# Attention, top-2 capacity-limited expert routing, expert MLPs and layer norm

A Trainium2 kernel in raw Bass, and a series of changes to it. Each change is traced through the code, then its result is given.

The kernel runs four stages: `attention`, `route`, `experts` and `last_norm`, each programming the engines separately and ordering them with explicit semaphores. In `route`, the Scalar engine applies Gelu, the Tensor engine forms logits and sums counts across groups of tokens, and the Vector engine computes a destination slot for every token choice. The slot lists are then summed in `ps[0]` by matmuls over lots of 8 columns of choices: `lane_hot` (even rows from the Pool engine, odd rows from the Scalar engine) against `col_hot` from the Vector engine, in two-slot rings guarded by `listed`, `lane_even`, `lane_odd` and `col_ready`. In `experts`, the Pool engine gathers token rows by indirect DMA, the other engines run each expert's matmuls on operands split into upper and lower parts, and the Pool engine scatters the weighted outputs into `acc` by accumulating DMA. `last_norm` normalises the rows of `acc` over a ring of five buffers.

## The inputs

The reference program's inputs, by name, type and shape:

~~~text
L0_attn_x: float32 [4, 2048, 256]
L0_attn_wq: float32 [256, 256]
L0_attn_wk: float32 [256, 256]
L0_attn_wv: float32 [256, 256]
L0_attn_wo: float32 [256, 256]
L0_ffn_r1_w: float32 [128, 262]
L0_ffn_r1_b: float32 [128]
L0_ffn_r2_w: float32 [32, 128]
L0_ffn_w_up: float32 [32, 1024, 256]
L0_ffn_w_down: float32 [32, 256, 512]
L0_ffn_a_up: float32 [16, 256, 256]
L0_ffn_a_down: float32 [16, 256, 128]
~~~

## The kernel

This version passes the check below. Parts that the changes do not touch are left out, as marked.

~~~python
from contextlib import ExitStack
import numpy as np
import concourse.bass as bass
from concourse import mybir
P = 128
HEADS = 4
HD = 64
D = 256
HID = 128
NSTAT = 6
E = 32
TOPK = 2
GROUPS = 16
INTER = 512
A_INTER = 128
ADAPT_SCALE = 0.05
LN_EPS = 1e-5
SPARSE_EPS = 1e-6
MASKED = -1e30
DROPPED = float(1 << 20)
THETA = (
    0x3F800000, 0x3F93CFE5, 0x3FAAB0D4, 0x3FC51C50, 0x3FE39EA9, 0x40036CF5, 0x4017C496, 0x402F4244,
# ... lines 23 to 26 left out
ALU = mybir.AluOpType
ACT = mybir.ActivationFunctionType
AX = mybir.AxisListType
# ... lines 30 to 33 left out
def wait(eng, semaphore, value, passed):
    eng.wait_ge(semaphore, value)
    if not isinstance(value, int):
        eng.sem_inc(passed, 1)
ONE = 1
AHEAD = 4
PROBS_RING = 8
PT_RING = 4
CH = 512
def raw(ap):
    return ap.bitcast(F32)
ROUNDS = (
# ... lines 46 to 55 left out
SHORT_ROUNDS = (
# ... lines 57 to 63 left out
ASIDE = ("qt", "kt", "proj", "v")
# ... lines 65 to 108 left out
def attention(nc, dram, NB, NT, hpre):
    S = NT * P
    units, chunks, banks, products_at, early, late, aside, bank, former = attention_slots(NT)
    CHUNKS = len(chunks)
# ... lines 113 to 134 left out
    with ExitStack() as ctx:
        def sb(name, shape, dt=F32):
            return ctx.enter_context(nc.sbuf_tensor(name, shape, dt))
        def sem(name):
            return ctx.enter_context(nc.semaphore(name))
        s_ps = ctx.enter_context(nc.psum_tensor("scores_ps", [P, AHEAD, CH], F32))
        t_ps = ctx.enter_context(nc.psum_tensor("probs_t_ps", [P, 2, CH], F32))
        o_ps = ctx.enter_context(nc.psum_tensor("out_ps", [P, HEADS, HD], F32))
        m_ps = ctx.enter_context(nc.psum_tensor("misc_ps", [P, CH], F32))
# ... lines 144 to 223 left out
        def _(sp):
            sp.dma_start(w_raw[:, 0:W_O], dram["w_qkv"]).then_inc(weights_loaded, 16)
            def load_xt(b, t, r, used):
                if used is not None:
                    wait(sp, xt_split, used, sp_passed)
                sp.dma_start(x_t[:, r], dram["x_t"][b, t]).then_inc(xt_loaded[r], 16)
            for t in range(2):
                load_xt(0, t, t, None)
            sp.dma_start(cos_sin[:], dram["cos_sin"]).then_inc(weights_loaded, 16)
            sp.dma_start(w_raw[:, W_O:W_R1], dram["w_o"]).then_inc(weights_loaded, 16)
            sp.dma_start(w_raw[:, W_R1:W_R1S], dram["w_r1"]).then_inc(weights_loaded, 16)
            sp.dma_start(w_raw[0:NSTAT, W_R1S:W_END], dram["w_r1s"]).then_inc(weights_loaded, 16)
            with sp.Fori(1, NT // 2) as j:
                for r in range(2):
                    load_xt(0, 2 * j + r, r, 2 * j + r - 1)
            def store(i, s):
                m = NT * i + s
                r = s % 2
                wait(sp, x1_ready, m + 1, sp_passed)
                row = i * S + (NT - 1 - s) * P
                for to in ("x1", "acc"):
                    sp.dma_start(dram[to][bass.ds(row, P), :], x1[:, r, 0:D]).then_inc(x1_stored[r], 16)
            def body(i, more):
                for s in range(NT):
                    t = NT - 1 - s
                    if more:
                        load_xt(i + 1, t, s % 2, NT * (i + 1) + s - 1)
                    if s >= 2 or not is_first(i):
                        wait(sp, resid_done, ONE + NT * i + s - 1, sp_passed)
                    row = i * S + t * P
                    sp.dma_start(x_row[:, s % 2, :], dram["x"][bass.ds(row, P), :]).then_inc(xrow_loaded[s % 2], 16)
                    if s >= 2:
                        store(i, s - 2)
                    elif not is_first(i):
                        store(i - 1, NT - 2 + s)
            batches(sp, body)
            for s in (NT - 2, NT - 1):
                store(NB - 1, s)
            for r in range(2):
                sp.wait_ge(x1_stored[r], 32 * (NT // 2) * NB)
        @block.tensor
        def _(pe):
            for semaphore in (values_done, scores_ready, probs_turned, attn_turned, x1_turned, kt_turned):
                pe.sem_inc(semaphore, ONE)
            def three(out, parts_l, parts_r, start=True, stop=True):
                for n, (a, b) in enumerate(((0, 0), (0, 1), (1, 0))):
                    mm = pe.matmul(out, parts_l(a), parts_r(b), start=start and n == 0, stop=stop and n == 2)
                return mm
            def project(out, ring, cols):
                for c in range(2):
                    mm = three(out, lambda a: x_t_parts[:, ring, a, c, :], lambda b: w_qkv[:, b, c, cols],
                               start=c == 0, stop=c == 1)
                return mm
            def turn_heads(out, first):
                for h in range(HEADS):
                    mm = pe.transpose(out[:, h * P:(h + 1) * P],
# ... lines 280 to 282 left out
            pe.wait_ge(masks_set, 3)
            def first_project(n, r, start=False):
                pe.wait_ge(xt_split, n + 1)
                if not start:
# ... lines 287 to 303 left out
            def body(i, more):
                reads, users = ([], []), [None, None]
                def claim(user, k, semaphore, value, beside=None):
                    a = int((user, k) in aside)
                    if users[a] != beside or beside is None:
# ... lines 309 to 361 left out
                def step(kind, k, i, more):
# ... lines 363 to 395 left out
                    elif kind == "hidden" and k % 2:
# ... lines 397 to 401 left out
                        three(out, lambda a: w_r1s[:, a, :], lambda b: x1_ts[:, b].rearrange("p a b -> p (a b)"),
                              start=False).then_inc(hid_done, 1)
                pe.wait_ge(k_lower, ONE + NT * (i + 1))
                pe.wait_ge(v_copied, ONE + NT * (i + 1))
# ... lines 406 to 413 left out
        def _(act):
            for semaphore in (exp_done, hid_copied, qk_copied, v_copied, q_copied, probs_copied[1]):
                act.sem_inc(semaphore, ONE)
            def upper_xt(n, r, loaded, start=False):
                act.wait_ge(xt_loaded[r], loaded)
                if not start:
# ... lines 420 to 428 left out
            def copy_roped(n):
                act.wait_ge(roped_ready, n + 1)
                act.copy(roped[:, :, 1], roped[:, :, 0]).then_inc(roped_twice, 1)
            def copy_qt(out_ps, n, cols):
                act.wait_ge(qt_turned, n + 1)
                act.copy(q_t[:, :, cols], out_ps.rearrange("p (h d) -> p h d", h=HEADS)).then_inc(q_copied, 1)
            def copy_kt(out_ps, n, cols):
                act.wait_ge(kt_turned, ONE + n + 1)
                act.copy(k_st[:, :, cols], out_ps.rearrange("p (h d) -> p h d", h=HEADS)).then_inc(k_upper, 1)
            def first_project(n, r, t, start=False):
                if start:
                    act.wait_ge(qk_proj, 1)
# ... lines 441 to 443 left out
                copy_v(s_ps[:, 2 + r, 0:D], n, t)
            def first_turned(n, cols):
                copy_qt(t_ps[:, 0, :], n, cols)
                copy_kt(t_ps[:, 1, :], n, cols)
# ... lines 448 to 462 left out
            def body(i, more):
# ... lines 464 to 496 left out
                def step(kind, k, i, more):
# ... lines 498 to 518 left out
                    elif kind == "stats":
# ... lines 520 to 522 left out
                        act.activation(squares[:], row, ACT.Square, accum_out=powers_of[:, 1:2])
                        act.activation(absolute[:], row, ACT.Abs).then_inc(abs_ready, 1)
                    elif kind == "x1t_read":
                        act.wait_ge(x1_turned, ONE + m + 1)
# ... lines 527 to 529 left out
                    elif kind == "hidden_read" and k % 2:
                        act.wait_ge(hid_done, NT // 2 * i + k // 2 + 1)
                        act.copy(hpre[:, bass.ds((i * NT + t) * P, 2 * P)], m_ps[:, D:2 * D]).then_inc(hid_copied, 1)
                act.wait_ge(q_copied, ONE + NT * (i + 1))
                for s in range(2):
# ... lines 535 to 540 left out
        def _(dve):
            for semaphore in (attn_ready, resid_done, k_lower, probs_copied[0], sums_read, rope_mul):
                dve.sem_inc(semaphore, ONE)
            dve.memset(power[:, 0:1], -0.5).then_inc(consts_set, 1)
            dve.memset(power[:, 1:3], 0.5).then_inc(consts_set, 1)
# ... lines 546 to 555 left out
            dve.tensor_tensor(w_r1s[:, 1, :], src, raw(w_r1s[:, 0, :]), ALU.subtract).then_inc(weights_split, 1)
            def lower_k(out_ps, n, cols):
                dve.wait_ge(k_upper, n + 1)
                low = k_st[HD:P, :, cols]
# ... lines 560 to 574 left out
            def body(i, more):
# ... lines 576 to 600 left out
                def step(kind, k, i, more):
# ... lines 602 to 609 left out
                    elif kind == "norm":
                        dve.wait_ge(values_done, ONE + CHUNKS * i + first_chunk[HEADS * (k + 1)])
                        dve.wait_ge(attn_turned, ONE + m)
                        dve.tensor_tensor(attn[:].rearrange("p (h d) -> p h d", h=HEADS), o_ps[:],
                                          norm_by[:, r].to_broadcast([P, HEADS, HD]), ALU.mult).then_inc(attn_ready, 1)
                    elif kind == "ot_read":
                        dve.wait_ge(attn_upper, m + 1)
# ... lines 617 to 626 left out
                    elif kind == "ln":
# ... lines 628 to 630 left out
                        dve.drain()
                        dve.tensor_scalar(mean_var[:, 2:3], mean_var[:, 1:2], LN_EPS, None, ALU.add).then_inc(var_ready, 1)
                    elif kind == "x1":
                        dve.wait_ge(rstd_ready, m + 1)
# ... lines 635 to 686 left out
            def body(i, more):
                def split_q(s):
                    t = NT - 1 - s
                    wait(pool, q_upper, NT * i + s + 1, pool_passed)
                    pool.tensor_tensor(q_parts[:, s % 2, 1], q_t[:, :, t * P:(t + 1) * P], raw(q_parts[:, s % 2, 0]),
                                       ALU.subtract).then_inc(q_split, 1)
                def main(g):
                    pass
                def step(kind, k, i, more):
                    m, n, t = NT * i + k, NT * (i + 1) + k, NT - 1 - k
                    if kind == "q_split":
                        split_q(k)
                    elif kind == "xt" and more:
                        lower_xt(n, k % 2)
                    elif kind == "proj_read" and more and ("proj", k) not in aside:
                        wait(pool, qk_copied, ONE + n + 1, pool_passed)
                        wait(pool, kt_turned, ONE + n, pool_passed)
                        rope_products(pool, cos_sin, qk[:, k % 2], products, t).then_inc(rope_mul, 1)
                    elif kind == "rope" and more and ("proj", k) not in aside:
                        wait(pool, rope_mul, ONE + n + 1, pool_passed)
                        rope_sums(pool, products, roped).then_inc(roped_ready, 1)
                    elif kind == "ln":
                        wait(pool, var_ready, m + 1, pool_passed)
                        pool.tensor_tensor(rstd[:], mean_var[:, 2:3], power[:, 0:1], ALU.pow).then_inc(rstd_ready, 1)
                    elif kind == "stats":
                        wait(pool, moments_ready, m + 1, pool_passed)
                        wait(pool, abs_ready, m + 1, pool_passed)
                        pool.tensor_tensor(x1[:, k % 2, D + 1:D + 5:3], powers_of[:], power[:, 1:3], ALU.pow)\
                            .then_inc(stats_ready, 1)
                for s in range(2):
                    split_q(s)
                walk(i, more, main, step)
# ... lines 719 to 733 left out
def route(nc, dram, NTT, cap, hpre, slot_token, slot_weight, w_raw, w_loaded):
    G = P // E
    TG = NTT // G
    N = TG * P
    SL = slot_token.shape[2]
    COLS = E * SL
    BITS = 30
    LOT = 8
    LOTS = NTT * TOPK // LOT
    assert TG % 4 == 0 and NTT % 16 == 0 and N <= 4096
    with ExitStack() as ctx:
        def sb(name, shape, dt=F32):
            return ctx.enter_context(nc.sbuf_tensor(name, shape, dt))
        def sem(name):
            return ctx.enter_context(nc.semaphore(name))
        ps = [ctx.enter_context(nc.psum_tensor(f"route_ps{b}", [P, 512], F32)) for b in range(8)]
# ... lines 750 to 753 left out
        best1, best2, best_w, total = (sb(n, one) for n in ("best1", "best2", "best_w", "total"))
        gate = sb("gate", [P, TG, G, TOPK])
        dest, dest_hi, dest_lo = (sb(n, [P, TG, G, TOPK]) for n in ("dest", "dest_hi", "dest_lo"))
        dest_i, hi_i, lo_i = (sb(n, [P, TG, G, TOPK], I32) for n in ("dest_i", "hi_i", "lo_i"))
        token1 = sb("token1", one)
        rank_e = sb("rank_e", [P, E])
        w_r2 = sb("w_r2", [P, E])
        b_r1 = sb("b_r1", [P, 1])
        ident = sb("ident2", [P, P])
        same_e = sb("same_e", [P, P])
        before_g = sb("before_g", [P, P])
        lane_hot = sb("lane_hot", [P, 2, LOT, P])
        lane_off = sb("lane_off", [P, 2, P])
        lane_at = sb("lane_at", [P, 2, LOT])
        col_eq = sb("col_eq", [P, 2, LOT, COLS])
        col_hot = sb("col_hot", [P, 2, LOT, 2, COLS])
        unit = sb("unit", [P, 1])
        key_b = sb("key_b", [P, N], BF16)
        passed_b = sb("passed_b", [P, N], BF16)
        iota_p = sb("iota_p", [P, P])
        iota_c = sb("iota_c", [P, COLS])
        thr = sb("thr", [P, 1])
        cand = sb("cand", [P, 1])
        dropped = sb("dropped", [P, 1], I32)
        cnt = sb("cnt", [P, 4])
        cnt_r = sb("cnt_r", [P, 2], F32R)
        same_r = sb("same_r", [P, P], F32R)
        need = sb("need", [P, 1])
        offset = sb("offset", [P, 1])
        base_e = sb("base_e", [P, 1])
        base_i = sb("base_i", [P, 1], I32)
        empty = sb("empty", [P, COLS])
        tok_f = sb("tok_f", [P, COLS])
        loaded, consts, cleared = sem("route_loaded"), sem("route_consts"), sem("route_cleared")
        gelu_done, logits_done, shifted, exped = sem("gelu_done"), sem("logits_done"), sem("shifted"), sem("exped")
        key_ready, key_turned, key_copied = sem("key_ready"), sem("key_turned"), sem("key_copied")
        counted, summed = sem("counted"), sem("summed")
        slots_ready, slots_turned = sem("slots_ready"), sem("slots_turned")
        dest_ready, lane_copied, lane_even, lane_odd = sem("dest_ready"), sem("lane_copied"), sem("lane_even"), sem("lane_odd")
        col_ready, listed = sem("col_ready"), sem("listed")
        LISTED, ODD = 2, LOT // 2 + 1
        def at(tensor, n, width=1):
            return tensor[:].rearrange("p a b c -> p (a b c)")[:, bass.ds(n, width)]
        pool_passed, sp_passed = sem("pool_passed_b"), sem("sp_passed_b")
        block = ctx.enter_context(nc.Block())
        @block.sync
        def _(sp):
            sp.dma_start(w_r2[:], dram["w_r2"]).then_inc(loaded, 16)
            sp.dma_start(b_r1[:], dram["b_r1"]).then_inc(loaded, 16)
            for e in range(2):
                load_weights(sp, dram, w_raw, w_loaded, e, 0, e)
        @block.gpsimd
        def _(pool):
            pool.memset(ident[:], 0.0).then_inc(cleared, 1)
            pool.memset(same_e[:], 0.0).then_inc(cleared, 1)
            pool.memset(before_g[:], 0.0).then_inc(cleared, 1)
            wait(pool, cleared, 3, pool_passed)
            pool.affine_select(out=ident[:], in_=ident[:], compare_op=ALU.not_equal, fill=1.0, base=0,
                               pattern=[[-1, P]], channel_multiplier=1).then_inc(consts, 1)
            pool.iota(iota_p[:], [[1, P]], base=0, channel_multiplier=0,
                      allow_small_or_imprecise_dtypes=True).then_inc(consts, 1)
            pool.iota(iota_c[:], [[1, COLS]], base=0, channel_multiplier=0,
                      allow_small_or_imprecise_dtypes=True).then_inc(consts, 1)
            pool.iota(rank_e[:], [[-1, E]], base=E, channel_multiplier=0,
                      allow_small_or_imprecise_dtypes=True).then_inc(consts, 1)
            pool.iota(token1[:], [[P, TG], [N, G]], base=1, channel_multiplier=1,
                      allow_small_or_imprecise_dtypes=True).then_inc(consts, 1)
            pool.iota(base_i[:], [[0, 1]], base=0, channel_multiplier=1).then_inc(consts, 1)
            n = 3
            for m, ds_ in ((same_e, range(1 - G, G)), (before_g, range(1, G))):
                for d in ds_:
                    wait(pool, cleared, n, pool_passed)
                    pool.affine_select(out=m[:], in_=m[:], compare_op=ALU.not_equal, fill=1.0, base=-d * E,
                                       pattern=[[1, P]], channel_multiplier=-1).then_inc(cleared, 1)
                    n += 1
            pool.sem_inc(lane_copied, ONE)
            wait(pool, dest_ready, 1, pool_passed)
            def lanes(b, r):
                wait(pool, listed, LISTED + b - 1, pool_passed)
                wait(pool, lane_odd, ODD + (LOT // 2) * (b - 1), pool_passed)
                pool.tensor_copy(lane_at[:, r], at(dest_lo, LOT * b, LOT)).then_inc(lane_copied, 1)
                wait(pool, lane_copied, ONE + b + 1, pool_passed)
                for n in range(0, LOT, 2):
                    pool.tensor_scalar(lane_hot[:, r, n, :], iota_p[:], lane_at[:, r, n:n + 1], None, ALU.is_equal)\
                        .then_inc(lane_even, 1)
            with pool.Fori(0, LOTS // 2) as j:
                for r in range(2):
                    lanes(2 * j + r, r)
        CLEARED = 3 + (2 * G - 1) + (G - 1)
        @block.scalar
        def _(act):
            act.wait_ge(loaded, 32)
            for b in range(NTT // 16):
                for g in range(G):
                    part = hpre[:, (g * TG + 4 * b) * P:(g * TG + 4 * b + 4) * P]
                    act.activation(part, part, ACT.Gelu, bias=b_r1[:]).then_inc(gelu_done, 1)
            act.sem_inc(lane_odd, ODD)
            act.wait_ge(shifted, NTT // 16)
            flat = prob[:].rearrange("p a b c -> p (a b c)")
            act.activation(flat, flat, ACT.Exp).then_inc(exped, 1)
            def lanes(b, r):
                act.wait_ge(lane_copied, ONE + b + 1)
                act.wait_ge(listed, LISTED + b - 1)
                for n in range(1, LOT, 2):
                    h = n // 2 % 2
                    act.activation(lane_off[:, h], iota_p[:], ACT.Abs, scale=-1.0, bias=lane_at[:, r, n:n + 1])
                    act.drain()
                    act.activation(lane_hot[:, r, n, :], lane_off[:, h], ACT.Relu, scale=-1.0, bias=unit[:])\
                       .then_inc(lane_odd, 1)
            with act.Fori(0, LOTS // 2) as j:
                for r in range(2):
                    lanes(2 * j + r, r)
        @block.tensor
        def _(pe):
            pe.wait_ge(loaded, 32)
            for b in range(NTT // 16):
                pe.wait_ge(gelu_done, G * (b + 1))
                for a in range(16):
                    q = 16 * b + a
                    tile = (q % G) * TG + q // G
                    mm = pe.matmul(ps[b][:, a * E:(a + 1) * E], hpre[:, tile * P:(tile + 1) * P], w_r2[:],
                                   start=True, stop=True)
                mm.then_inc(logits_done, 1)
            pe.wait_ge(consts, 1)
            pe.wait_ge(key_ready, 1)
            for j in range(TG):
                mm = pe.transpose(ps[4 + j // 4][:, (j % 4) * P:(j % 4 + 1) * P],
                                  routed[:, j].rearrange("p g e -> p (g e)"), ident[:])
                if j % 4 == 3:
                    mm.then_inc(key_turned, 1)
            pe.wait_ge(cleared, CLEARED)
            with pe.Fori(0, BITS) as i:
                pe.wait_ge(counted, i + 1)
                pe.matmul(ps[0][:, 0:2], same_r[:], cnt_r[:], start=True, stop=True).then_inc(summed, 1)
            for n, (m, c) in enumerate(((same_e, 1), (before_g, 2), (before_g, 3))):
                pe.wait_ge(counted, BITS + 1 + n)
                pe.matmul(ps[1 + n][:, 0:1], m[:], cnt[:, c:c + 1], start=True, stop=True).then_inc(summed, 1)
            pe.wait_ge(slots_ready, 1)
            for j in range(TG):
                mm = pe.transpose(ps[4 + j // 4][:, (j % 4) * P:(j % 4 + 1) * P], count[:, j * P:(j + 1) * P], ident[:])
            mm.then_inc(slots_turned, 1)
            def lists(b, r, first=False, last=False):
                pe.wait_ge(col_ready, b + 1)
                for n in range(LOT):
                    if n % 2:
                        pe.wait_ge(lane_odd, ODD + LOT // 2 * b + n // 2 + 1)
                    else:
                        pe.wait_ge(lane_even, LOT // 2 * b + n // 2 + 1)
                    mm = pe.matmul(ps[0][:, 0:2 * COLS], lane_hot[:, r, n, :], col_hot[:, r, n].rearrange("p a b -> p (a b)"),
                                   start=first and n == 0, stop=last and n == LOT - 1, skip_group_check=True)
                mm.then_inc(listed, 1)
            pe.sem_inc(listed, LISTED)
            lists(0, 0, first=True)
            lists(1, 1)
            with pe.Fori(1, LOTS // 2 - 1) as j:
                for r in range(2):
                    lists(2 * j + r, r)
            lists(LOTS - 2, 0)
            lists(LOTS - 1, 1, last=True)
        @block.vector
        def _(dve):
            def bc(x):
                return x[:].rearrange("p a b -> p (a b)").unsqueeze(2).to_broadcast([P, NTT, E])
            def rows(x):
                return x[:].rearrange("p a b c -> p (a b) c")
            m1 = best1[:].rearrange("p a b -> p (a b)")
            for b in range(NTT // 16):
                dve.wait_ge(logits_done, b + 1)
                logits = ps[b][:].rearrange("p (a e) -> p a e", e=E)
                dve.tensor_reduce(m1[:, 16 * b:16 * (b + 1)], logits, AX.X, ALU.max)
                dve.drain()
                dve.tensor_tensor(rows(prob)[:, 16 * b:16 * (b + 1), :], logits,
                                  m1[:, 16 * b:16 * (b + 1)].unsqueeze(2).to_broadcast([P, 16, E]),
                                  ALU.subtract).then_inc(shifted, 1)
            dve.wait_ge(exped, 1)
# ... lines 929 to 1015 left out
            dve.drain()
            dve.scalar_tensor_tensor(offset[:], base_e[:], float(SL * P), ps[3][:, 0:1], ALU.mult, ALU.add)
            dve.drain()
            dve.scalar_tensor_tensor(count[:], count[:], offset[:], above[:], ALU.add, ALU.mult).then_inc(slots_ready, 1)
            dve.wait_ge(slots_turned, 1)
            for c in range(TG // 4):
                dve.tensor_copy(rows(prob)[:, 16 * c:16 * (c + 1), :], ps[4 + c][:].rearrange("p (a e) -> p a e", e=E))
            dve.drain()
            for k, hit in enumerate((hit1, hit2)):
                dve.tensor_tensor(rows(work), rows(hit), rows(prob), ALU.mult)
                dve.drain()
                dve.tensor_reduce(dest[:, :, :, k], work[:], AX.X, ALU.add)
                dve.drain()
            dve.tensor_scalar(dest_i[:], dest[:], -1.0, None, ALU.add)
            dve.drain()
            dve.tensor_scalar(hi_i[:], dest_i[:], 7, None, ALU.arith_shift_right)
            dve.tensor_scalar(lo_i[:], dest_i[:], P - 1, None, ALU.bitwise_and)
            dve.drain()
            dve.tensor_copy(dest_hi[:], hi_i[:])
            dve.tensor_copy(dest_lo[:], lo_i[:]).then_inc(dest_ready, 1)
            dve.drain()
            def columns(b, r):
                full_lot = [P, LOT // TOPK, TOPK, COLS]
                eq = col_eq[:, r].rearrange("p (q k) c -> p q k c", k=TOPK)
                cols = iota_c[:].unsqueeze(1).to_broadcast([P, LOT, COLS])
                dve.tensor_tensor(col_eq[:, r], cols, at(dest_hi, LOT * b, LOT).unsqueeze(2).to_broadcast([P, LOT, COLS]),
                                  ALU.is_equal)
                dve.drain()
                dve.wait_ge(listed, LISTED + b - 1)
                q = LOT // TOPK
                tok = token1[:].rearrange("p a b -> p (a b)")[:, bass.ds(q * b, q)]
                dve.tensor_tensor(col_hot[:, r, :, 0, :].rearrange("p (q k) c -> p q k c", k=TOPK), eq,
                                  tok.unsqueeze(2).unsqueeze(3).to_broadcast(full_lot), ALU.mult)
                dve.tensor_tensor(col_hot[:, r, :, 1, :], col_eq[:, r],
                                  at(gate, LOT * b, LOT).unsqueeze(2).to_broadcast([P, LOT, COLS]), ALU.mult)\
                   .then_inc(col_ready, 1)
            with dve.Fori(0, LOTS // 2) as j:
                for r in range(2):
                    columns(2 * j + r, r)
            dve.wait_ge(listed, LISTED + LOTS)
            dve.tensor_scalar(empty[:], ps[0][:, 0:COLS], 0.0, DROPPED, ALU.is_equal, ALU.mult)
            dve.tensor_copy(slot_weight[:].rearrange("p a b -> p (a b)"), ps[0][:, COLS:2 * COLS])
            dve.drain()
            dve.scalar_tensor_tensor(tok_f[:], ps[0][:, 0:COLS], -1.0, empty[:], ALU.add, ALU.add)
            dve.drain()
            dve.tensor_copy(slot_token[:].rearrange("p a b -> p (a b)"), tok_f[:])
UP = 2 * 2 * INTER
DOWN = INTER // P * D
AUP = 2 * 2 * A_INTER
ADOWN = D
W = UP + DOWN + AUP + ADOWN
def load_weights(sp, dram, w_raw, w_loaded, e, group, r):
    sp.dma_start(w_raw[:, r, 0:UP + DOWN], dram["w_expert"][e]).then_inc(w_loaded[r], 16)
    sp.dma_start(w_raw[:, r, UP + DOWN:], dram["w_adapter"][group]).then_inc(w_loaded[r], 16)
def experts(nc, dram, T, cap, slot_token, slot_weight, w_raw, w_loaded):
    SL = slot_token.shape[2]
    slots = [min(P, cap - t * P) for t in range(SL)]
    PAIRS = INTER // P + 1
    PART = W // PAIRS
    assert W % PAIRS == 0 and SL >= 2
    with ExitStack() as ctx:
        def sb(name, shape, dt=F32):
            return ctx.enter_context(nc.sbuf_tensor(name, shape, dt))
        def sem(name):
            return ctx.enter_context(nc.semaphore(name))
        up_ps = ctx.enter_context(nc.psum_tensor("up_ps", [P, 2, 2, 512], F32))
        y_ps = ctx.enter_context(nc.psum_tensor("y_ps", [P, 2, 512], F32))
        x_ps = ctx.enter_context(nc.psum_tensor("x_ps", [P, 2, 512], F32))
# ... lines 1084 to 1104 left out
        block = ctx.enter_context(nc.Block())
        def pairs_of_experts(eng, body):
            for r in range(2):
                body(r, r, first=True, last=False)
            with eng.Fori(1, E // 2 - 1) as i:
                for r in range(2):
                    body(2 * i + r, r, first=False, last=False)
            for r in range(2):
                body(E - 2 + r, r, first=False, last=r == 1)
        def ring(e, r):
            return (e - r) // 2
        def lists(tensor, e):
            return tensor[:, bass.ds(e, 1), :].rearrange("p a b -> p (a b)")
        @block.sync
        def _(sp):
            with sp.Fori(1, E // 2) as i:
                for r in range(2):
                    wait(sp, w_split, PAIRS * (2 * i + r - 1), sp_passed)
                    load_weights(sp, dram, w_raw, w_loaded, 2 * i + r, i, r)
        @block.gpsimd
        def _(pool):
            pool.memset(ident[:], 0.0).then_inc(cleared, 1)
            pool.memset(rows[:], 0.0).then_inc(cleared, 1)
            wait(pool, cleared, 2, pool_passed)
            pool.affine_select(out=ident[:], in_=ident[:], compare_op=ALU.not_equal, fill=1.0, base=0,
                               pattern=[[-1, P]], channel_multiplier=1).then_inc(ident_set, 1)
            def gather(e, r, free):
                if free:
                    wait(pool, xe_turned, e - 1, pool_passed)
                    wait(pool, gathered[r], 16 * SL * ring(e, r), pool_passed)
                pool.tensor_copy(token_in[:, r, :], lists(slot_token, e)).then_inc(listed_in, 1)
                wait(pool, listed_in, e + 1, pool_passed)
                for t, n in enumerate(slots):
                    pool.indirect_dma_start(
                        out=rows[0:n, r, t, :], out_offset=None, in_=dram["x1"],
                        in_offset=bass.IndirectOffsetOnAxis(ap=token_in[0:n, r, t:t + 1], axis=0),
                        bounds_check=T - 1, oob_is_err=False).then_inc(gathered[r], 16)
            def stage(e, r, free):
                if free:
                    wait(pool, scattered, 16 * SL * (e - 1), pool_passed)
                    wait(pool, out_ready, SL * (e - 1), pool_passed)
                pool.tensor_copy(token[:, r, :], lists(slot_token, e)).then_inc(staged, 1)
                pool.tensor_copy(weight[:, r, :], lists(slot_weight, e)).then_inc(staged, 1)
            def scatter(e, r):
                wait(pool, staged, 2 * e + 2, pool_passed)
                wait(pool, scattered, 16 * SL * e, pool_passed)
                for t, n in enumerate(slots):
                    wait(pool, out_ready, SL * e + t + 1, pool_passed)
                    pool.indirect_dma_start(
                        out=dram["acc"], out_offset=bass.IndirectOffsetOnAxis(ap=token[0:n, r, t:t + 1], axis=0),
                        in_=out[0:n, r, t, :], in_offset=None, bounds_check=T - 1, oob_is_err=False,
                        compute_op=ALU.add).then_inc(scattered, 16)
            def body(e, r, first, ahead):
                if ahead:
                    gather(e + 2, r, True)
                stage(e, r, not first)
                scatter(e, r)
            for r in range(2):
                gather(r, r, False)
            for r in range(2):
                body(r, r, first=True, ahead=True)
            with pool.Fori(1, E // 2 - 1) as i:
                for r in range(2):
                    body(2 * i + r, r, first=False, ahead=True)
            for r in range(2):
                body(E - 2 + r, r, first=False, ahead=False)
            wait(pool, scattered, 16 * SL * E, pool_passed)
        @block.tensor
        def _(pe):
            pe.wait_ge(ident_set, 1)
            def turn(e, r):
                pe.wait_ge(gathered[r], 16 * SL * (ring(e, r) + 1))
                pe.wait_ge(xe_split, e)
                for c in range(2):
                    for t, n in enumerate(slots):
                        mm = pe.transpose(x_ps[:, c, t * P:t * P + n], rows[0:n, r, t, c * P:(c + 1) * P], ident[0:n, 0:n])
                mm.then_inc(xe_turned, 1)
            def passes(o, left, right, start, stop):
# ... lines 1183 to 1185 left out
            def up(e, r):
                pe.wait_ge(w_split, PAIRS * (e + 1))
                pe.wait_ge(xe_split, e + 1)
                for p in range(PAIRS):
                    ring_p = (PAIRS * r + p) % 2
                    if not isinstance(e, int) or PAIRS * e + p >= 2:
                        pe.wait_ge(h_done, PAIRS * e + p - 1)
                    for half in range(2):
# ... lines 1194 to 1201 left out
            def down(e, r):
# ... lines 1203 to 1208 left out
                for t, p in order:
# ... lines 1210 to 1213 left out
                    if p == PAIRS - 1:
                        mm.then_inc(down_done, 1)
            def body(e, r, first, last):
                up(e, r)
                if not last:
                    turn(e + 1, 1 - r)
                down(e, r)
            turn(0, 0)
            pairs_of_experts(pe, body)
        def columns(tensor, p):
            return tensor[:, p * PART:(p + 1) * PART]
        @block.scalar
        def _(act):
            def upper_w(e, r, p):
                act.copy(columns(w[:, r, 0], p), columns(w_raw[:, r], p)).then_inc(w_upper, 1)
            def upper_x(e):
                act.wait_ge(xe_turned, e + 1)
                act.copy(x_t[:, 0], x_ps[:, :, 0:cap]).then_inc(xe_upper, 1)
            act.wait_ge(w_loaded[0], 32)
            for p in range(PAIRS):
                upper_w(0, 0, p)
            upper_x(0)
            def body(e, r, first, last):
                if not last:
                    act.wait_ge(w_loaded[1 - r], 32 * (ring(e + 1, 1 - r) + 1))
                    act.wait_ge(down_done, SL * e)
                for p in range(PAIRS):
                    ring_p = (PAIRS * r + p) % 2
                    act.wait_ge(pair_done, PAIRS * e + p + 1)
                    if not isinstance(e, int) or PAIRS * e + p >= 2:
                        act.wait_ge(h_done, PAIRS * e + p - 1)
                    act.activation(silu[:, ring_p], up_ps[:, ring_p, 0, 0:cap], ACT.Silu).then_inc(silu_done, 1)
                    if not last:
                        upper_w(e + 1, 1 - r, p)
                    act.wait_ge(h_done, PAIRS * e + p + 1)
                    act.copy(h_parts[:, 0, p, 0:cap], h[:, ring_p]).then_inc(h_upper, 1)
                if not last:
                    upper_x(e + 1)
                for t, n in enumerate(slots):
                    act.wait_ge(down_done, SL * e + t + 1)
                    if t == 0:
                        if not first:
                            act.wait_ge(scattered, 16 * SL * (e - 1))
                        act.wait_ge(staged, 2 * e + 2)
                    act.activation(out[0:n, r, t, :], y_ps[0:n, t % 2, 0:D], ACT.Copy,
                                   scale=weight[0:n, r, t:t + 1]).then_inc(out_ready, 1)
            pairs_of_experts(act, body)
        @block.vector
        def _(dve):
            dve.memset(raw(h_parts[:, :, :, cap:]), 0.0)
            def lower_w(e, r, p):
                dve.wait_ge(w_upper, PAIRS * e + p + 1)
                dve.tensor_tensor(columns(w[:, r, 1], p), columns(w_raw[:, r], p), columns(raw(w[:, r, 0]), p),
                                  ALU.subtract).then_inc(w_split, 1)
            def lower_x(e):
                dve.wait_ge(xe_upper, e + 1)
                dve.tensor_tensor(x_t[:, 1], x_ps[:, :, 0:cap], raw(x_t[:, 0]), ALU.subtract).then_inc(xe_split, 1)
            for p in range(PAIRS):
                lower_w(0, 0, p)
            lower_x(0)
            def body(e, r, first, last):
                for p in range(PAIRS):
                    ring_p = (PAIRS * r + p) % 2
                    dve.wait_ge(silu_done, PAIRS * e + p + 1)
                    if not isinstance(e, int) or PAIRS * e + p >= 2:
                        dve.wait_ge(h_split, PAIRS * e + p - 1)
                    factor = 1.0 if p < PAIRS - 1 else ADAPT_SCALE
                    dve.scalar_tensor_tensor(h[:, ring_p], silu[:, ring_p], factor, up_ps[:, ring_p, 1, 0:cap],
                                             ALU.mult, ALU.mult).then_inc(h_done, 1)
                    if not last:
                        lower_w(e + 1, 1 - r, p)
                    dve.wait_ge(h_upper, PAIRS * e + p + 1)
                    dve.tensor_tensor(h_parts[:, 1, p, 0:cap], h[:, ring_p], raw(h_parts[:, 0, p, 0:cap]),
                                      ALU.subtract).then_inc(h_split, 1)
                if not last:
                    lower_x(e + 1)
            pairs_of_experts(dve, body)
def last_norm(nc, acc, out, NTT):
    A = 4
    RING = 5
    N = NTT // A
    src, dst = (x.rearrange("(n a p) d -> n p a d", a=A, p=P) for x in (acc, out))
    assert N >= RING
    with ExitStack() as ctx:
        def sb(name, shape, dt=F32):
            return ctx.enter_context(nc.sbuf_tensor(name, shape, dt))
        def sem(name):
            return ctx.enter_context(nc.semaphore(name))
# ... lines 1302 to 1316 left out
        def _(sp):
            def store(n):
                wait(sp, normed, n + 1, sp_passed)
                sp.dma_start(dst[n], y[:, n % RING]).then_inc(stored[n % RING], 16)
            for n in range(N):
                if n >= RING:
                    store(n - RING)
                sp.dma_start(x[:, n % RING], src[n]).then_inc(loaded[n % RING], 16)
            for n in range(N - RING, N):
                store(n)
            for r in range(RING):
                sp.wait_ge(stored[r], 16 * len(range(r, N, RING)))
        @block.gpsimd
        def _(pool):
            pool.memset(power[:], -0.5).then_inc(power_set, 1)
            wait(pool, power_set, 1, pool_passed)
            for n in range(N):
                wait(pool, var_ready, n + 1, pool_passed)
                pool.tensor_tensor(rstd[:, n % RING], var[:, n % RING], power[:], ALU.pow).then_inc(rstd_ready, 1)
        @block.scalar
        def _(act):
            for n in range(N):
                r = n % RING
                act.wait_ge(shift_ready, n + 1)
                if n >= RING:
                    act.wait_ge(stored[r], 16 * (n // RING))
                for a in range(A):
                    ins = act.activation(y[:, r, a], x[:, r, a], ACT.Identity, scale=rstd[:, r, a:a + 1],
                                         bias=shift[:, r, a:a + 1])
                ins.then_inc(normed, 1)
        @block.vector
        def _(dve):
            def moments(n):
                r = n % RING
                dve.wait_ge(loaded[r], 16 * (n // RING + 1))
                for a in range(A):
                    dve.bn_stats(stats[:, n % 2, a], x[:, r, a])
                dve.drain()
                for a in range(A):
                    dve.bn_aggr(mean_var[:, r, a], stats[:, n % 2, a])
                dve.drain()
                dve.tensor_scalar(var[:, r].unsqueeze(2), mean_var[:, r, :, 1:2], LN_EPS, None, ALU.add).then_inc(var_ready, 1)
            def shifts(n):
                r = n % RING
                dve.wait_ge(rstd_ready, n + 1)
                dve.scalar_tensor_tensor(shift[:, r].unsqueeze(2), mean_var[:, r, :, 0:1], -1.0, rstd[:, r].unsqueeze(2),
                                         ALU.mult, ALU.mult).then_inc(shift_ready, 1)
            for n in range(N + 1):
                if n < N:
                    moments(n)
                if n:
                    shifts(n - 1)
def build(nc, dram, out, NB, NT):
    NTT = NB * NT
    T = NTT * P
    cap = 5 * T // (4 * E)
    SL = -(-cap // P)
    for name in ("x1", "acc"):
        dram[name] = nc.dram_tensor(f"{name}_rows", (T, D), F32).ap()
    with ExitStack() as ctx:
        slot_token = ctx.enter_context(nc.sbuf_tensor("slot_token", [P, E, SL], I32))
        slot_weight = ctx.enter_context(nc.sbuf_tensor("slot_weight", [P, E, SL], F32))
        w_loaded = [ctx.enter_context(nc.semaphore(f"w_loaded{r}")) for r in range(2)]
        hpre = ctx.enter_context(nc.sbuf_tensor("hpre", [P, T], F32))
        attention(nc, dram, NB, NT, hpre)
        w_raw = ctx.enter_context(nc.sbuf_tensor("w_raw", [P, 2, W], F32))
# ... lines 1383 to 1393 left out
def kernel(**inputs):
# ... lines 1395 to 1398 left out
    NB, S, _ = x.shape
    NT = S // P
# ... lines 1401 to 1417 left out
    dram = {k[3:]: nc.dram_tensor(k, v.shape, F32, kind="ExternalInput").ap() for k, v in arrays.items()}
    out = nc.dram_tensor("out_rows_dram", (NB * S, D), F32, kind="ExternalOutput").ap()
# ... lines 1420 to 1423 left out
~~~

## The check

Each version is built for the chip and then run in the instruction-level simulator with its race detector on. The run must end, and the outputs must be finite and agree with the reference within bounds. A version can fail by a data race (a PSUM bank conflict among them), a semaphore race, a deadlock, NaN or inf, wrong values, a read of memory that it has not written, or a refusal by the build. The simulator fills memory that was never written with NaN and refuses most reads of bytes that still belong to an earlier tile.

## Change 1, to the kernel above

~~~diff
--- before.py
+++ after.py
@@ -764,8 +764,6 @@
         before_g = sb("before_g", [P, P])
         lane_hot = sb("lane_hot", [P, 2, LOT, P])
         lane_off = sb("lane_off", [P, 2, P])
-        lane_at = sb("lane_at", [P, 2, LOT])
-        col_eq = sb("col_eq", [P, 2, LOT, COLS])
         col_hot = sb("col_hot", [P, 2, LOT, 2, COLS])
         unit = sb("unit", [P, 1])
         key_b = sb("key_b", [P, N], BF16)
@@ -826,19 +824,6 @@
                     pool.affine_select(out=m[:], in_=m[:], compare_op=ALU.not_equal, fill=1.0, base=-d * E,
                                        pattern=[[1, P]], channel_multiplier=-1).then_inc(cleared, 1)
                     n += 1
-            pool.sem_inc(lane_copied, ONE)
-            wait(pool, dest_ready, 1, pool_passed)
-            def lanes(b, r):
-                wait(pool, listed, LISTED + b - 1, pool_passed)
-                wait(pool, lane_odd, ODD + (LOT // 2) * (b - 1), pool_passed)
-                pool.tensor_copy(lane_at[:, r], at(dest_lo, LOT * b, LOT)).then_inc(lane_copied, 1)
-                wait(pool, lane_copied, ONE + b + 1, pool_passed)
-                for n in range(0, LOT, 2):
-                    pool.tensor_scalar(lane_hot[:, r, n, :], iota_p[:], lane_at[:, r, n:n + 1], None, ALU.is_equal)\
-                        .then_inc(lane_even, 1)
-            with pool.Fori(0, LOTS // 2) as j:
-                for r in range(2):
-                    lanes(2 * j + r, r)
         CLEARED = 3 + (2 * G - 1) + (G - 1)
         @block.scalar
         def _(act):
@@ -847,22 +832,20 @@
                 for g in range(G):
                     part = hpre[:, (g * TG + 4 * b) * P:(g * TG + 4 * b + 4) * P]
                     act.activation(part, part, ACT.Gelu, bias=b_r1[:]).then_inc(gelu_done, 1)
-            act.sem_inc(lane_odd, ODD)
             act.wait_ge(shifted, NTT // 16)
             flat = prob[:].rearrange("p a b c -> p (a b c)")
             act.activation(flat, flat, ACT.Exp).then_inc(exped, 1)
-            def lanes(b, r):
-                act.wait_ge(lane_copied, ONE + b + 1)
-                act.wait_ge(listed, LISTED + b - 1)
+            act.wait_ge(dest_ready, 1)
+            for b in range(LOTS):
+                r = b % 2
+                if b >= 2:
+                    act.wait_ge(listed, b - 1)
                 for n in range(1, LOT, 2):
                     h = n // 2 % 2
-                    act.activation(lane_off[:, h], iota_p[:], ACT.Abs, scale=-1.0, bias=lane_at[:, r, n:n + 1])
+                    act.activation(lane_off[:, h], iota_p[:], ACT.Abs, scale=-1.0, bias=at(dest_lo, LOT * b + n))
                     act.drain()
                     act.activation(lane_hot[:, r, n, :], lane_off[:, h], ACT.Relu, scale=-1.0, bias=unit[:])\
                        .then_inc(lane_odd, 1)
-            with act.Fori(0, LOTS // 2) as j:
-                for r in range(2):
-                    lanes(2 * j + r, r)
         @block.tensor
         def _(pe):
             pe.wait_ge(loaded, 32)
@@ -892,24 +875,15 @@
             for j in range(TG):
                 mm = pe.transpose(ps[4 + j // 4][:, (j % 4) * P:(j % 4 + 1) * P], count[:, j * P:(j + 1) * P], ident[:])
             mm.then_inc(slots_turned, 1)
-            def lists(b, r, first=False, last=False):
-                pe.wait_ge(col_ready, b + 1)
+            for b in range(LOTS):
+                r = b % 2
                 for n in range(LOT):
+                    pe.wait_ge(col_ready, LOT * b + n + 1)
                     if n % 2:
-                        pe.wait_ge(lane_odd, ODD + LOT // 2 * b + n // 2 + 1)
-                    else:
-                        pe.wait_ge(lane_even, LOT // 2 * b + n // 2 + 1)
+                        pe.wait_ge(lane_odd, LOT // 2 * b + n // 2 + 1)
                     mm = pe.matmul(ps[0][:, 0:2 * COLS], lane_hot[:, r, n, :], col_hot[:, r, n].rearrange("p a b -> p (a b)"),
-                                   start=first and n == 0, stop=last and n == LOT - 1, skip_group_check=True)
+                                   start=b == 0 and n == 0, stop=b == LOTS - 1 and n == LOT - 1, skip_group_check=True)
                 mm.then_inc(listed, 1)
-            pe.sem_inc(listed, LISTED)
-            lists(0, 0, first=True)
-            lists(1, 1)
-            with pe.Fori(1, LOTS // 2 - 1) as j:
-                for r in range(2):
-                    lists(2 * j + r, r)
-            lists(LOTS - 2, 0)
-            lists(LOTS - 1, 1, last=True)
         @block.vector
         def _(dve):
             def bc(x):
@@ -1034,25 +1008,20 @@
             dve.tensor_copy(dest_hi[:], hi_i[:])
             dve.tensor_copy(dest_lo[:], lo_i[:]).then_inc(dest_ready, 1)
             dve.drain()
-            def columns(b, r):
-                full_lot = [P, LOT // TOPK, TOPK, COLS]
-                eq = col_eq[:, r].rearrange("p (q k) c -> p q k c", k=TOPK)
-                cols = iota_c[:].unsqueeze(1).to_broadcast([P, LOT, COLS])
-                dve.tensor_tensor(col_eq[:, r], cols, at(dest_hi, LOT * b, LOT).unsqueeze(2).to_broadcast([P, LOT, COLS]),
-                                  ALU.is_equal)
-                dve.drain()
-                dve.wait_ge(listed, LISTED + b - 1)
-                q = LOT // TOPK
-                tok = token1[:].rearrange("p a b -> p (a b)")[:, bass.ds(q * b, q)]
-                dve.tensor_tensor(col_hot[:, r, :, 0, :].rearrange("p (q k) c -> p q k c", k=TOPK), eq,
-                                  tok.unsqueeze(2).unsqueeze(3).to_broadcast(full_lot), ALU.mult)
-                dve.tensor_tensor(col_hot[:, r, :, 1, :], col_eq[:, r],
-                                  at(gate, LOT * b, LOT).unsqueeze(2).to_broadcast([P, LOT, COLS]), ALU.mult)\
-                   .then_inc(col_ready, 1)
-            with dve.Fori(0, LOTS // 2) as j:
-                for r in range(2):
-                    columns(2 * j + r, r)
-            dve.wait_ge(listed, LISTED + LOTS)
+            token = token1[:].rearrange("p a b -> p (a b)")
+            for b in range(LOTS):
+                r = b % 2
+                if b >= 2:
+                    dve.wait_ge(listed, b - 1)
+                for n in range(LOT):
+                    k = LOT * b + n
+                    if n % 2 == 0:
+                        dve.tensor_scalar(lane_hot[:, r, n, :], iota_p[:], at(dest_lo, k), None, ALU.is_equal)
+                    dve.tensor_scalar(col_hot[:, r, n, 0, :], iota_c[:], at(dest_hi, k), token[:, k // TOPK:k // TOPK + 1],
+                                      ALU.is_equal, ALU.mult)
+                    dve.tensor_scalar(col_hot[:, r, n, 1, :], iota_c[:], at(dest_hi, k), at(gate, k),
+                                      ALU.is_equal, ALU.mult).then_inc(col_ready, 1)
+            dve.wait_ge(listed, LOTS)
             dve.tensor_scalar(empty[:], ps[0][:, 0:COLS], 0.0, DROPPED, ALU.is_equal, ALU.mult)
             dve.tensor_copy(slot_weight[:].rearrange("p a b -> p (a b)"), ps[0][:, COLS:2 * COLS])
             dve.drain()
~~~

The slot-listing loops of `route` are unrolled, the Pool engine's share is dropped, and the Vector engine builds the even `lane_hot` rows and both `col_hot` halves straight from `dest_lo` and `dest_hi`. Two things are to be checked: whether the rebased counts of `listed`, `lane_odd` and `col_ready` order every write and read of the two-slot rings, and whether `iota_p` is complete before the Scalar engine reads it.

`listed` now starts at 0 and gains 1 on the last matmul of each lot. Both writers place `wait_ge(listed, b - 1)` before lot b from b = 2 on, and slot `r = b % 2` last served lot b - 2. Matmuls complete in program order (the Trainium skill, TensorE page), so no row is overwritten unread. In the other direction, `lane_odd` gains 4 a lot and is awaited at 4b + 1 to 4b + 4. `col_ready` gains one a row, on the last Vector write of that row; the even `lane_hot` write stands ahead of it in a strict FIFO queue. `dve.wait_ge(listed, LOTS)` needs every lot.

`iota_p` precedes the ten affine selects that take `cleared` from 3 to 13, which is `CLEARED` at G = 4. A Pool instruction completes once all eight cores finish it, and each core takes its shares in order (GPSIMD page). The Tensor engine awaits `CLEARED` before raising `slots_turned`, the Vector engine awaits `slots_turned` before `dest_ready`, and the Scalar engine awaits `dest_ready`. `iota_p` is complete at its first read there.

Verdict: it passes the check.

Result: the version passed the check.

## Change 2, on top of change 1

~~~diff
--- before.py
+++ after.py
@@ -764,6 +764,8 @@
         before_g = sb("before_g", [P, P])
         lane_hot = sb("lane_hot", [P, 2, LOT, P])
         lane_off = sb("lane_off", [P, 2, P])
+        lane_at = sb("lane_at", [P, 2, LOT])
+        col_eq = sb("col_eq", [P, 2, LOT, COLS])
         col_hot = sb("col_hot", [P, 2, LOT, 2, COLS])
         unit = sb("unit", [P, 1])
         key_b = sb("key_b", [P, N], BF16)
@@ -824,6 +826,19 @@
                     pool.affine_select(out=m[:], in_=m[:], compare_op=ALU.not_equal, fill=1.0, base=-d * E,
                                        pattern=[[1, P]], channel_multiplier=-1).then_inc(cleared, 1)
                     n += 1
+            pool.sem_inc(lane_copied, ONE)
+            wait(pool, dest_ready, 1, pool_passed)
+            def lanes(b, r):
+                wait(pool, listed, LISTED + b - 1, pool_passed)
+                wait(pool, lane_odd, ODD + (LOT // 2) * (b - 1), pool_passed)
+                pool.tensor_copy(lane_at[:, r], at(dest_lo, LOT * b, LOT)).then_inc(lane_copied, 1)
+                wait(pool, lane_copied, ONE + b + 1, pool_passed)
+                for n in range(0, LOT, 2):
+                    pool.tensor_scalar(lane_hot[:, r, n, :], iota_p[:], lane_at[:, r, n:n + 1], None, ALU.is_equal)\
+                        .then_inc(lane_even, 1)
+            with pool.Fori(0, LOTS // 2) as j:
+                for r in range(2):
+                    lanes(2 * j + r, r)
         CLEARED = 3 + (2 * G - 1) + (G - 1)
         @block.scalar
         def _(act):
@@ -832,20 +847,22 @@
                 for g in range(G):
                     part = hpre[:, (g * TG + 4 * b) * P:(g * TG + 4 * b + 4) * P]
                     act.activation(part, part, ACT.Gelu, bias=b_r1[:]).then_inc(gelu_done, 1)
+            act.sem_inc(lane_odd, ODD)
             act.wait_ge(shifted, NTT // 16)
             flat = prob[:].rearrange("p a b c -> p (a b c)")
             act.activation(flat, flat, ACT.Exp).then_inc(exped, 1)
-            act.wait_ge(dest_ready, 1)
-            for b in range(LOTS):
-                r = b % 2
-                if b >= 2:
-                    act.wait_ge(listed, b - 1)
+            def lanes(b, r):
+                act.wait_ge(lane_copied, ONE + b + 1)
+                act.wait_ge(listed, LISTED + b - 1)
                 for n in range(1, LOT, 2):
                     h = n // 2 % 2
-                    act.activation(lane_off[:, h], iota_p[:], ACT.Abs, scale=-1.0, bias=at(dest_lo, LOT * b + n))
+                    act.activation(lane_off[:, h], iota_p[:], ACT.Abs, scale=-1.0, bias=lane_at[:, r, n:n + 1])
                     act.drain()
                     act.activation(lane_hot[:, r, n, :], lane_off[:, h], ACT.Relu, scale=-1.0, bias=unit[:])\
                        .then_inc(lane_odd, 1)
+            with act.Fori(0, LOTS // 2) as j:
+                for r in range(2):
+                    lanes(2 * j + r, r)
         @block.tensor
         def _(pe):
             pe.wait_ge(loaded, 32)
~~~

The Pool and Scalar `lanes` loops return with `lane_at` and `col_eq`, while the Tensor and Vector engines keep their unrolled loops. Two things are to be checked: whether the starting values and thresholds of `listed` and `lane_odd` agree between the engines that raise them and those that wait, and whether each even row of `lane_hot` has a single writer ordered against the matmul that reads it.

`act.sem_inc(lane_odd, ODD)` gives `lane_odd` 5 in one step, ahead of the `lanes` loop. The Tensor engine still waits at `LOT // 2 * b + n // 2 + 1`, which for lot 0 is 1, 2, 3 and 4 at n = 1, 3, 5 and 7: all met before any odd row exists. `listed` starts at 0 and rises only at a lot's end, while the Pool's `LISTED + b - 1` asks for 1 at b = 0.

The Pool therefore cannot raise `lane_copied` to 2 before lot 0's last matmul, and the Scalar engine's `lanes(0, 0)` waits for that 2. The matmul at n = 0 finds its row, written by the Vector engine. The one at n = 1 needs only `col_ready` 2 and `lane_odd` 1, and reads `lane_hot[:, 0, 1, :]`, which `route` has not written. Those bytes still belong to an earlier tensor, and the simulator refuses the read.

The even rows have two writers, Vector and Pool, and no engine awaits `lane_even`. That second fault is met later, because the Pool's first such write stands behind `listed` 1.

Verdict: it reads memory that it has not written, or goes out of bounds.

Result: the version read memory that it had not written, or went out of bounds.

~~~text
RuntimeError: Attempt to read data for sbuf tensor lane_hot (id: 76) accessed memory that's potentially conflicting with
  - probs_t (line 137, 
~~~

## Change 3, to the kernel above

This one passes the check and is taken as given; later changes start from it.

~~~diff
--- before.py
+++ after.py
@@ -1154,20 +1154,13 @@
                         out=dram["acc"], out_offset=bass.IndirectOffsetOnAxis(ap=token[0:n, r, t:t + 1], axis=0),
                         in_=out[0:n, r, t, :], in_offset=None, bounds_check=T - 1, oob_is_err=False,
                         compute_op=ALU.add).then_inc(scattered, 16)
-            def body(e, r, first, ahead):
-                if ahead:
-                    gather(e + 2, r, True)
+            def body(e, r, first, last):
+                if not last:
+                    gather(e + 1, 1 - r, not first or r == 1)
                 stage(e, r, not first)
                 scatter(e, r)
-            for r in range(2):
-                gather(r, r, False)
-            for r in range(2):
-                body(r, r, first=True, ahead=True)
-            with pool.Fori(1, E // 2 - 1) as i:
-                for r in range(2):
-                    body(2 * i + r, r, first=False, ahead=True)
-            for r in range(2):
-                body(E - 2 + r, r, first=False, ahead=False)
+            gather(0, 0, False)
+            pairs_of_experts(pool, body)
             wait(pool, scattered, 16 * SL * E, pool_passed)
         @block.tensor
         def _(pe):
~~~

## Change 4, on top of change 3

~~~diff
--- before.py
+++ after.py
@@ -847,7 +847,6 @@
                 for g in range(G):
                     part = hpre[:, (g * TG + 4 * b) * P:(g * TG + 4 * b + 4) * P]
                     act.activation(part, part, ACT.Gelu, bias=b_r1[:]).then_inc(gelu_done, 1)
-            act.sem_inc(lane_odd, ODD)
             act.wait_ge(shifted, NTT // 16)
             flat = prob[:].rearrange("p a b c -> p (a b c)")
             act.activation(flat, flat, ACT.Exp).then_inc(exped, 1)
~~~

The Scalar engine's initial `act.sem_inc(lane_odd, ODD)` in `route` is removed, and the thresholds built on `ODD` stay. Two things are to be checked: whether the Pool engine's first wait on `lane_odd` can be met before the Scalar engine's `lanes` needs `lane_copied`, and whether the counts that `lists` awaits on `lane_odd` match the increments that remain.

`ODD` is `LOT // 2 + 1` = 5, and without the `sem_inc` `lane_odd` starts at 0. The Pool's `lanes(0, 0)` passes its wait for `listed` 1, because `pe.sem_inc(listed, LISTED)` gives 2. It then asks `lane_odd` for `ODD + (LOT // 2) * (b - 1)` = 5 - 4 = 1. Only the Scalar engine's `ACT.Relu` in `lanes` now adds to `lane_odd`. In front of it stands `act.wait_ge(lane_copied, ONE + b + 1)`, a wait for 2. `lane_copied` holds the 1 of `pool.sem_inc(lane_copied, ONE)`, and the second comes from the Pool's `tensor_copy`, which follows its wait on `lane_odd`. The Pool waits for the Scalar engine and the Scalar engine for the Pool: the circle is closed at lot 0.

The counts in `lists` are short as well. At n = 1 lot 0 asks `lane_odd` for 6, while lot 0's four Scalar rows could bring only 4. That second fault is not reached: at n = 0 the Tensor engine already waits for `lane_even` 1, whose Pool instruction lies behind the blocked wait. `listed` stays at 2, so the Vector engine stops at `columns(2, 0)`, which needs 3.

Verdict: it deadlocks.

Result: the version deadlocked.

~~~text
DeadlockException: Deadlock detected!
simulate(): machine quiescent with 37 timeline(s) still parked — deadlock:
  Core 0: ACT waits for PL, PL waits for ACT.
  The program has branches, so an instruction said to be still to come may never run.
  Core 0: ACT is stuck at I-19058 (RegisterAlu, just before kernel.py:858): lane_copied (Sem170) is 1 and must be >= 2. PL I-18986 (TensorCopy, kernel.py:834) would add 1, but comes 2 instructions after I-18985, where PL is stuck; 1 more instruction w
~~~
